# Extra matmuls on the tensor engine in the counting steps of the edge sort

A Trainium2 kernel in raw Bass, reviewed for correctness before it was run.

## The reference

~~~python
import numpy as np
import jax
import jax.numpy as jnp
def _softmax(x, axis=-1):
    return jax.nn.softmax(x, axis=axis)
def _gelu(x):
    return jax.nn.gelu(x, approximate=True)
def _silu(x):
    return jax.nn.silu(x)
def _sigmoid(x):
    return jax.nn.sigmoid(x)
def _layernorm(x, axis=-1, eps=1e-05):
    m = jnp.mean(x, axis=axis, keepdims=True)
    v = jnp.var(x, axis=axis, keepdims=True)
    return (x - m) / jnp.sqrt(v + eps)
def _scatter_add(tgt, idx, src, axis=0):
    return tgt.at[idx].add(src)
def _segment_sum(src, seg, n):
    return jax.ops.segment_sum(src, seg, n)
kernel_name = 'mk_gnn_resnorm_d4_gnn_r8_561e7b'
def setup_inputs(seed: int=0):
    np.random.seed(seed)
    _w = jnp.asarray
    def _rec_inputs():
        import jax
        import jax.numpy as jnp
        _gk = jax.random.key(seed)
        x = -0.0009044 + 1 * jax.random.normal(jax.random.fold_in(_gk, 1), (12500, 16), jnp.float32)
        _s = jax.random.randint(jax.random.fold_in(_gk, 2), (200000,), 0, 12500, jnp.int32)
        _d = jax.random.randint(jax.random.fold_in(_gk, 3), (200000,), 0, 12500, jnp.int32)
        _loop = jnp.arange(12500, dtype=jnp.int32)
        src = jnp.concatenate([_s, _d, _loop])
        dst = jnp.concatenate([_d, _s, _loop])
        _o = jnp.argsort(dst, stable=True)
        src = src[_o]
        dst = dst[_o]
        edge_attr_16 = -0.00010739 + 0.99994 * jax.random.normal(jax.random.fold_in(_gk, 12), (412500, 16), jnp.float32)
        edge_type_8 = jax.random.randint(jax.random.fold_in(_gk, 14), (412500,), 0, 8, jnp.int32)
        return (x, src, dst, edge_attr_16, edge_type_8)
    x, src, dst, edge_attr_16, edge_type_8 = _rec_inputs()
    def _L0_gnn_setup():
        import jax, jax.numpy as jnp
        import numpy as np
        N_NODES = 12500
        N_EDGES = 125000
        MSG_DIM = 16
        HID_DIM = 16
        N_EDGE_TYPE = 8
        key = jax.random.key(seed)
        ks = jax.random.split(key, 9)
        features = jax.random.normal(ks[0], (N_NODES, HID_DIM), dtype=jnp.float32)
        edge_src = jax.random.randint(ks[1], (N_EDGES,), 0, N_NODES, dtype=jnp.int32)
        edge_dst = jax.random.randint(ks[2], (N_EDGES,), 0, N_NODES, dtype=jnp.int32)
        edge_type = jax.random.randint(ks[3], (N_EDGES,), 0, N_EDGE_TYPE, dtype=jnp.int32)
        edge_emb = jax.random.normal(ks[4], (N_EDGE_TYPE, MSG_DIM * HID_DIM), dtype=jnp.float32) * 0.1
        s = 1.0 / np.sqrt(HID_DIM)
        w_ih = jax.random.uniform(ks[5], (3 * HID_DIM, MSG_DIM), minval=-s, maxval=s, dtype=jnp.float32)
        w_hh = jax.random.uniform(ks[6], (3 * HID_DIM, HID_DIM), minval=-s, maxval=s, dtype=jnp.float32)
        b_ih = jax.random.uniform(ks[7], (3 * HID_DIM,), minval=-s, maxval=s, dtype=jnp.float32)
        b_hh = jax.random.uniform(ks[8], (3 * HID_DIM,), minval=-s, maxval=s, dtype=jnp.float32)
        return {'features': features, 'edge_src': edge_src, 'edge_dst': edge_dst, 'edge_type': edge_type, 'edge_emb': edge_emb, 'w_ih': w_ih, 'w_hh': w_hh, 'b_ih': b_ih, 'b_hh': b_hh}
    _L0_gnn_all = _L0_gnn_setup()
    _L0_gnn_in = {k: v for k, v in _L0_gnn_all.items() if k in ('edge_emb', 'w_ih', 'w_hh', 'b_ih', 'b_hh')}
    del _L0_gnn_all
    def _L1_gnn_setup():
        import jax, jax.numpy as jnp
        import numpy as np
        IN_FEATS = 16
        OUT_FEATS = 16
        EDGE_FEATS = 16
        N_NODES = 6250
        N_EDGES = 100000
        key = jax.random.key(seed)
        k = jax.random.split(key, 7)
        feat = jax.random.normal(k[0], (N_NODES, IN_FEATS), dtype=jnp.float32)
        efeat = jax.random.normal(k[1], (N_EDGES, EDGE_FEATS), dtype=jnp.float32)
        We = jax.random.normal(k[2], (EDGE_FEATS, IN_FEATS * OUT_FEATS), dtype=jnp.float32) * 0.1
        be = jax.random.normal(k[3], (IN_FEATS * OUT_FEATS,), dtype=jnp.float32) * 0.1
        bias = jax.random.normal(k[4], (OUT_FEATS,), dtype=jnp.float32) * 0.1
        src = jax.random.randint(k[5], (N_EDGES,), 0, N_NODES, dtype=jnp.int64 if jax.config.jax_enable_x64 else jnp.int32)
        dst = jnp.sort(jax.random.randint(k[6], (N_EDGES,), 0, N_NODES, dtype=jnp.int64 if jax.config.jax_enable_x64 else jnp.int32))
        return {'feat': feat, 'efeat': efeat, 'We': We, 'be': be, 'bias': bias, 'src': src, 'dst': dst, 'num_nodes': N_NODES}
    _L1_gnn_all = _L1_gnn_setup()
    _L1_gnn_in = {k: v for k, v in _L1_gnn_all.items() if k in ('We', 'be', 'bias')}
    del _L1_gnn_all
    def _L2_gnn_setup():
        import jax, jax.numpy as jnp
        import numpy as np
        NUM_ENTITIES = 12500
        NUM_RELATIONS = 8
        NUM_CLASSES = 16
        HIDDEN = 16
        NUM_EDGES = 400000
        def rgcn_conv(x, src, dst, edge_type, W, root, bias):
            num_nodes = x.shape[0]
            x_src = x[src]
            msg = jnp.zeros((src.shape[0], W.shape[2]), x.dtype)
            for r in range(NUM_RELATIONS):
                msg = msg + jnp.where((edge_type == r)[:, None], x_src @ W[r], jnp.zeros((), x.dtype))
            cnt = jnp.zeros((num_nodes, NUM_RELATIONS), x.dtype).at[dst, edge_type].add(1.0)
            norm = 1.0 / jnp.maximum(cnt[dst, edge_type], 1.0)
            agg = jax.ops.segment_sum(msg * norm[:, None], dst, num_segments=num_nodes)
            return agg + x @ root + bias
        key = jax.random.key(seed)
        ks = jax.random.split(key, 9)
        s = 1.0 / np.sqrt(HIDDEN)
        edge_index = jax.random.randint(ks[0], (2, NUM_EDGES), 0, NUM_ENTITIES, dtype=jnp.int32)
        edge_type = jax.random.randint(ks[1], (NUM_EDGES,), 0, NUM_RELATIONS, dtype=jnp.int32)
        return {'embed': jax.random.normal(ks[2], (NUM_ENTITIES, HIDDEN), jnp.float32), 'W1': jax.random.normal(ks[3], (NUM_RELATIONS, HIDDEN, HIDDEN), jnp.float32) * s, 'root1': jax.random.normal(ks[4], (HIDDEN, HIDDEN), jnp.float32) * s, 'b1': jnp.zeros((HIDDEN,), jnp.float32), 'W2': jax.random.normal(ks[5], (NUM_RELATIONS, HIDDEN, NUM_CLASSES), jnp.float32) * s, 'root2': jax.random.normal(ks[6], (HIDDEN, NUM_CLASSES), jnp.float32) * s, 'b2': jnp.zeros((NUM_CLASSES,), jnp.float32), 'edge_index': edge_index, 'edge_type': edge_type}
    _L2_gnn_all = _L2_gnn_setup()
    _L2_gnn_in = {k: v for k, v in _L2_gnn_all.items() if k in ('W1', 'root1', 'b1', 'W2', 'root2', 'b2')}
    del _L2_gnn_all
    def _L3_gnn_setup():
        import jax, jax.numpy as jnp
        import numpy as np
        STALK_DIM = 16
        N_NODES = 6250
        N_EDGES = 50000
        HIDDEN = 64
        key = jax.random.key(seed)
        k1, k2, k3, k4 = jax.random.split(key, 4)
        d = STALK_DIM
        x = jax.random.normal(k1, (N_NODES, d), dtype=jnp.float32)
        edge_index = jax.random.randint(k2, (2, N_EDGES), 0, N_NODES, dtype=jnp.int64)
        W1 = jax.random.normal(k3, (HIDDEN, 2 * d), dtype=jnp.float32) * (1.0 / np.sqrt(2 * d))
        b1 = jnp.zeros((HIDDEN,), dtype=jnp.float32)
        W2 = jax.random.normal(k4, (d, HIDDEN), dtype=jnp.float32) * (1.0 / np.sqrt(HIDDEN))
        b2 = jnp.zeros((d,), dtype=jnp.float32)
        return {'x': x, 'edge_index': edge_index, 'W1': W1, 'b1': b1, 'W2': W2, 'b2': b2}
    _L3_gnn_all = _L3_gnn_setup()
    _L3_gnn_in = {k: v for k, v in _L3_gnn_all.items() if k in ('W1', 'b1', 'W2', 'b2')}
    del _L3_gnn_all
    return {'x': x, 'src': src, 'dst': dst, 'edge_attr_16': edge_attr_16, 'edge_type_8': edge_type_8, 'L0_gnn_edge_emb': _L0_gnn_in['edge_emb'], 'L0_gnn_w_ih': _L0_gnn_in['w_ih'], 'L0_gnn_w_hh': _L0_gnn_in['w_hh'], 'L0_gnn_b_ih': _L0_gnn_in['b_ih'], 'L0_gnn_b_hh': _L0_gnn_in['b_hh'], 'L1_gnn_We': _L1_gnn_in['We'], 'L1_gnn_be': _L1_gnn_in['be'], 'L1_gnn_bias': _L1_gnn_in['bias'], 'L2_gnn_W1': _L2_gnn_in['W1'], 'L2_gnn_root1': _L2_gnn_in['root1'], 'L2_gnn_b1': _L2_gnn_in['b1'], 'L2_gnn_W2': _L2_gnn_in['W2'], 'L2_gnn_root2': _L2_gnn_in['root2'], 'L2_gnn_b2': _L2_gnn_in['b2'], 'L3_gnn_W1': _L3_gnn_in['W1'], 'L3_gnn_b1': _L3_gnn_in['b1'], 'L3_gnn_W2': _L3_gnn_in['W2'], 'L3_gnn_b2': _L3_gnn_in['b2']}
def reference(x, src, dst, edge_attr_16, edge_type_8, L0_gnn_edge_emb, L0_gnn_w_ih, L0_gnn_w_hh, L0_gnn_b_ih, L0_gnn_b_hh, L1_gnn_We, L1_gnn_be, L1_gnn_bias, L2_gnn_W1, L2_gnn_root1, L2_gnn_b1, L2_gnn_W2, L2_gnn_root2, L2_gnn_b2, L3_gnn_W1, L3_gnn_b1, L3_gnn_W2, L3_gnn_b2):
    import jax
    import jax.numpy as jnp
    def _L0_gnn_ref(features, edge_src, edge_dst, edge_type, edge_emb, w_ih, w_hh, b_ih, b_hh):
        import jax, jax.numpy as jnp
        import numpy as np
        N_NODES = 12500
        N_EDGES = 125000
        MSG_DIM = 16
        HID_DIM = 16
        N_EDGE_TYPE = 8
        n_nodes = features.shape[0]
        A = edge_emb[edge_type].reshape(-1, MSG_DIM, HID_DIM)
        h_src = features[edge_src]
        msg = jnp.einsum('emh,eh->em', A, h_src)
        m = jax.ops.segment_sum(msg, edge_dst, num_segments=n_nodes)
        gi = m @ w_ih.T + b_ih
        gh = features @ w_hh.T + b_hh
        i_r, i_z, i_n = jnp.split(gi, 3, axis=-1)
        h_r, h_z, h_n = jnp.split(gh, 3, axis=-1)
        r = jax.nn.sigmoid(i_r + h_r)
        z = jax.nn.sigmoid(i_z + h_z)
        n = jnp.tanh(i_n + r * h_n)
        h_new = (1.0 - z) * n + z * features
        return h_new
    def _L1_gnn_ref(feat, efeat, We, be, bias, src, dst, num_nodes):
        import jax, jax.numpy as jnp
        import numpy as np
        IN_FEATS = 16
        OUT_FEATS = 16
        EDGE_FEATS = 16
        N_NODES = 6250
        N_EDGES = 100000
        w = (efeat @ We + be).reshape(-1, IN_FEATS, OUT_FEATS)
        m = jnp.einsum('ei,eio->eo', feat[src], w)
        neigh = jax.ops.segment_sum(m, dst, num_segments=num_nodes)
        return neigh + feat + bias
    def _L2_gnn_ref(embed, W1, root1, b1, W2, root2, b2, edge_index, edge_type):
        import jax, jax.numpy as jnp
        import numpy as np
        NUM_ENTITIES = 12500
        NUM_RELATIONS = 8
        NUM_CLASSES = 16
        HIDDEN = 16
        NUM_EDGES = 400000
        def rgcn_conv(x, src, dst, edge_type, W, root, bias):
            num_nodes = x.shape[0]
            x_src = x[src]
            msg = jnp.zeros((src.shape[0], W.shape[2]), x.dtype)
            for r in range(NUM_RELATIONS):
                msg = msg + jnp.where((edge_type == r)[:, None], x_src @ W[r], jnp.zeros((), x.dtype))
            cnt = jnp.zeros((num_nodes, NUM_RELATIONS), x.dtype).at[dst, edge_type].add(1.0)
            norm = 1.0 / jnp.maximum(cnt[dst, edge_type], 1.0)
            agg = jax.ops.segment_sum(msg * norm[:, None], dst, num_segments=num_nodes)
            return agg + x @ root + bias
        src, dst = (edge_index[0], edge_index[1])
        h = rgcn_conv(embed, src, dst, edge_type, W1, root1, b1)
        h = jax.nn.relu(h)
        h = rgcn_conv(h, src, dst, edge_type, W2, root2, b2)
        return jax.nn.log_softmax(h, axis=1)
    def _L3_gnn_ref(x, edge_index, W1, b1, W2, b2):
        import jax, jax.numpy as jnp
        import numpy as np
        STALK_DIM = 16
        N_NODES = 6250
        N_EDGES = 50000
        HIDDEN = 64
        d = x.shape[1]
        n = x.shape[0]
        src, dst = (edge_index[0], edge_index[1])
        xs, xd = (x[src], x[dst])
        def reflection(a, b):
            h = jax.nn.relu(jnp.concatenate([a, b], axis=1) @ W1.T + b1)
            return h @ W2.T + b2
        def householder(v):
            vn = v / jnp.maximum(jnp.linalg.norm(v, axis=1, keepdims=True), 1e-12)
            return jnp.eye(d, dtype=v.dtype)[None] - 2.0 * vn[:, :, None] * vn[:, None, :]
        F_s = householder(reflection(xs, xd))
        F_d = householder(reflection(xd, xs))
        L_sd = -jnp.einsum('eki,ekj->eij', F_s, F_d)
        ones_e = jnp.ones(src.shape[0], dtype=x.dtype)
        deg = jnp.zeros(n, dtype=x.dtype).at[src].add(ones_e).at[dst].add(ones_e)
        deg_inv_sqrt = 1.0 / jnp.sqrt(jnp.maximum(deg, 1e-05))
        coef = deg_inv_sqrt[src] * deg_inv_sqrt[dst]
        msg_s = coef[:, None] * jnp.einsum('eij,ej->ei', L_sd, xd)
        msg_d = coef[:, None] * jnp.einsum('eji,ej->ei', L_sd, xs)
        out = x - jnp.zeros_like(x).at[src].add(msg_s) - jnp.zeros_like(x).at[dst].add(msg_d)
        return jax.nn.relu(out)
    edge_index = jnp.stack([src, dst])
    x = _layernorm(x + _L0_gnn_ref(x, src, dst, edge_type_8, L0_gnn_edge_emb, L0_gnn_w_ih, L0_gnn_w_hh, L0_gnn_b_ih, L0_gnn_b_hh), axis=-1)
    x = _layernorm(x + _L1_gnn_ref(x, edge_attr_16, L1_gnn_We, L1_gnn_be, L1_gnn_bias, src, dst, 12500), axis=-1)
    x = _layernorm(x + _L2_gnn_ref(x, L2_gnn_W1, L2_gnn_root1, L2_gnn_b1, L2_gnn_W2, L2_gnn_root2, L2_gnn_b2, edge_index, edge_type_8), axis=-1)
    x = _layernorm(x + _L3_gnn_ref(x, edge_index, L3_gnn_W1, L3_gnn_b1, L3_gnn_W2, L3_gnn_b2), axis=-1)
    return x
_drawn_inputs = setup_inputs
def setup_inputs(seed=0):
    import zlib
    import numpy as np
    out = dict(_drawn_inputs(seed))
    spreads = {'L2_gnn_b1': (0.0, 0.1),
     'L2_gnn_b2': (0.0, 0.1),
     'L3_gnn_b1': (0.0, 0.399),
     'L3_gnn_b2': (0.0, 0.34)}
    factors = {'L1_gnn_bias': 3.838}
    for name, (base, spread) in spreads.items():
        noise = np.random.default_rng([zlib.crc32(name.encode()), seed]).standard_normal(out[name].shape)
        drawn = base * np.exp(spread * noise) if base else spread * noise
        out[name] = jnp.asarray(drawn.astype(out[name].dtype))
    for name, factor in factors.items():
        out[name] = (out[name] * factor).astype(out[name].dtype)
    return out
~~~

## The kernel before

This version passed the check below.

Parts that the change does not touch are left out, as marked.

~~~python
from contextlib import ExitStack, contextmanager
import concourse.bass as bass
import concourse.mybir as mybir
import numpy as np
F32, I32, BF16 = mybir.dt.float32, mybir.dt.int32, mybir.dt.bfloat16
F16, F8, I16 = mybir.dt.float16, mybir.dt.float8e4, mybir.dt.int16
ALU = mybir.AluOpType
ACT = mybir.ActivationFunctionType
AX = mybir.AxisListType
P = 128
N_NODES = 12500
N_EDGES = 412500
D = 16
TYPES = 8
BLOCKS = -(-N_NODES // P)
NODE_PAD = BLOCKS * P
JUNK = NODE_PAD - 1
LAST_NODES = N_NODES - (BLOCKS - 1) * P
REAL_TILES = -(-N_EDGES // P)
LOAD_GROUPS = -(-REAL_TILES // P)
TILES = LOAD_GROUPS * P
LAST_FULL = N_EDGES // P - (LOAD_GROUPS - 1) * P
LAST_EDGES = N_EDGES % P
G = 4
Q = 4
QUADS = -(-BLOCKS // Q)
C = 5
SPARE = 3
FIFTH = 3277
RING = 8
ATTR_TILES = TILES
GROUP = 320
GROUPS = N_NODES // GROUP
SELF = GROUPS
NT = GROUPS + 1
BATCH = 10
BATCHES = NT // BATCH
SPREAD = 3
HOTS = GROUPS * SPREAD + 1
SLOTS = QUADS * P * NT
TRASH = SLOTS + TILES * P
RW = D + 5
ST_SEL = HOTS * P
ST_KIND = ST_SEL + NT * P
ST_CODE = ST_KIND + NT * 8
ST_SELT = ST_CODE + NT * 4
ST_BYTES = ST_SELT + NT * P
NOWHERE = 1000000.0
ATTR_SHARE = 18
SORT_SHARE = 15
LOCAL = 4095
T_BIG = 4096.0
ONES = 2
XW = D + ONES
AW = D + 1
X3W = 20
HID = 64
EPS = 1e-5
EVEN = "the count is even, and the loop goes by twos"
assert all(n * FIFTH >> 14 == n // C for n in range(TILES + C)) and (TILES + C) * FIFTH < 1 << 24
BOUNDED = "a block's range ends with the last tile, and a step or two of pads follow"
def memory(nc, ctx):
    m = type("Memory", (), {})()
    m.dma_sem = lambda name: ctx.enter_context(nc.semaphore(name))
    sb = lambda name, shape, dt=F32: ctx.enter_context(nc.sbuf_tensor(name, shape, dt))
# ... lines 66 to 70 left out
    m.ident = sb("ident", [P, P])
    m.ident_b = sb("ident_b", [P, P], BF16)
    m.ident_h = sb("ident_h", [P, P], F16)
    m.upper = sb("upper", [P, P])
    m.upper_b = sb("upper_b", [P, P], BF16)
    m.ones_b = sb("ones_b", [P, P], BF16)
    m.lower = sb("lower", [P, P])
# ... lines 78 to 107 left out
def memory_after_sort(nc, ctx, m):
    sb = lambda name, shape, dt=F32: ctx.enter_context(nc.sbuf_tensor(name, shape, dt))
# ... lines 110 to 115 left out
def stage_semaphores(nc, prefix):
    with ExitStack() as ctx:
        used = []
        def sem(name):
            used.append(ctx.enter_context(nc.semaphore(f"{prefix}_{name}")))
# ... lines 121 to 127 left out
def load_and_constants(nc, m, e, a, tables, rec, spills):
    with ExitStack() as ctx:
        sb = lambda name, shape, dt=F32: ctx.enter_context(nc.sbuf_tensor(name, shape, dt))
        pb = lambda name, shape: ctx.enter_context(nc.psum_tensor(name, shape, F32))
# ... lines 132 to 168 left out
        with nc.Block() as block:
# ... lines 170 to 301 left out
            def _(dve):
# ... lines 303 to 329 left out
                dve.wait_ge(consts_made, 4)
                v.tensor_copy(m.ident_b[:, :], m.ident[:, :])
                wide = [P, BLOCKS, LOAD_GROUPS]
                per_tile = lambda t: t[:, :].unsqueeze(1).to_broadcast(wide)
# ... lines 334 to 405 left out
                link(v.tensor_scalar(e.key[:, :], ia, float(P * NT), None, ALU.mult))
                link(v.tensor_tensor(e.key[:, :], e.key[:, :], fa[:, :], ALU.add))
                link(v.tensor_scalar(fa[:, :], e.fields[:, :, 1], float(N_NODES), NOWHERE, ALU.is_ge, ALU.mult))
                link(v.tensor_tensor(e.key[:, :], e.key[:, :], fa[:, :], ALU.add))
                link(v.tensor_copy(m.ident_h[:, :], m.ident[:, :]))
                link(v.tensor_copy(m.upper_b[:, :], m.upper[:, :]))
                v.memset(m.ones_b[:, :], 1.0)
def sort_pass(nc, m, e, attr, rec, lines, stream, tail):
    with ExitStack() as ctx:
        sb = lambda n, shape, dt=F32: ctx.enter_context(nc.sbuf_tensor(f"sort_{n}", shape, dt))
        pb = lambda n, shape: ctx.enter_context(nc.psum_tensor(f"sort_{n}", shape, F32))
        sem = ctx.enter_context(stage_semaphores(nc, "sort"))
        ring = sb("ring", [P, RING, Q, C, RW])
        idx = sb("idx", [P, RING, Q, C], I32)
        keys = sb("keys", [P, RING, Q, C])
        key_bias = sb("key_bias", [P, QUADS, Q])
        hot_all = sb("hot", [P, 2, 2, Q // 2 * (C + 1) * NT], BF16)
        hots_of = hot_all.rearrange("p a w (q c g) -> p a w q c g", q=Q // 2, c=C + 1)
        row_first = sb("row_first", [P, QUADS])
        row = sb("row", [P, NT])
        base = sb("base", [P, Q, NT])
        before = sb("before", [P, Q, C, NT])
        rank, off, inside, here, slot, away, part, whole, over = (
            sb(n, [P, Q, C]) for n in ("rank", "off", "inside", "here", "slot", "away", "part", "whole", "over"))
        late_wide = sb("late", [P, Q * (C + 1)], BF16)
        late_of = late_wide.rearrange("p (q c) -> p q c", q=Q)
        late = late_of[:, :, 0:C]
        late_base = sb("late_base", [P, Q])
        none = sb("none", [P, Q, C], I32)
        trash = sb("trash", [P, Q, C])
        recb = sb("recb", [P, 2, NT, RW])
        cols = sb("cols", [P, 2, 2, 3, NT], F16)
        square = sb("square", [P, 2, NT])
        cols_t = sb("cols_t", [3 * NT, 2, P], F16)
        rows = [sb(f"rows{h}", [3, NT, 2, P], F16) for h in range(2)]
        window = sb("window", [3, SPREAD + 1, P], F16)
        window_bias = sb("window_bias", [P, SPREAD + 1])
        line_at = sb("line_at", [3, SPREAD + 3])
        made = sb("made", [P, 2, ST_BYTES // 2], BF16)
        spill_f = sb("spill_f", [1, Q])
        spill_i = sb("spill_i", [1, Q], I32)
        spill_sum = [sb(f"spill_sum{k}", [1, Q]) for k in range(2)]
        zero_rec = sb("zero_rec", [P, RW])
        ends_room = m.own48.rearrange("p b k f -> p (b k f)").bitcast(F8)
        sources = sb("sources", [P, 2, 2, SORT_SHARE], BF16)
        lo1 = [ends_room[:, h * SORT_SHARE * P:(h + 1) * SORT_SHARE * P].rearrange("p (t n) -> p t n", n=P) for h in range(2)]
        hi_at = 2 * SORT_SHARE * P
        hi1 = [ends_room[:, hi_at + h * SORT_SHARE * BLOCKS:hi_at + (h + 1) * SORT_SHARE * BLOCKS]
               .rearrange("p (t n) -> p t n", n=BLOCKS) for h in range(2)]
        HALF = Q // 2
        ps_count = pb("ps_count", [P, 2, 2, 512])
        ps_sums = ps_count[:, :, :, 0:HALF * (C + 1) * NT].rearrange("p a w (q c g) -> p a w q c g", q=HALF, c=C + 1)
        ps_before = ps_sums[:, :, :, :, 0:C, :]
        ps_total = ps_sums[:, :, :, :, C, :]
        ps_late_all = pb("ps_late", [P, 512])
        ps_cols = ps_late_all[0:3 * NT, P:3 * P].rearrange("p (w n) -> p w n", w=2)
        ps_late_sums = ps_late_all[:, 0:Q * (C + 1)].rearrange("p (q c) -> p q c", q=Q)
        ps_late = ps_late_sums[:, :, 0:C]
        ps_late_total = ps_late_sums[:, :, C]
        ps_rows = pb("ps_rows", [P, 2, 4, P])
        ps_hist = pb("ps_hist", [P, 512])
        hist = ps_hist[:, 0:BLOCKS]
        row_banks = [ps_rows.rearrange("p w k n -> p (w k) n")]
        row_banks += [ps_count[:, a, :, :].rearrange("p w (k n) -> p (w k) n", n=P) for a in range(2)]
        (keys_ready, fields_ready, idx_ready, scattered, hot_made, counted, taken, late_made, late_counted, step,
         rows_ready, rows_taken, codes_made, built, passed, sp_passed, base_made, ring_made, spill_made,
         dve_passed, pe_passed, act_passed, x_made, squares_made, kinds_made, cols_turned, cols_taken, line_made,
         sources_taken, ends_made, ends_summed, hist_done) = (
            sem(n) for n in (
                "keys_ready", "fields_ready", "idx_ready", "scattered", "hot_made", "counted", "taken", "late_made",
                "late_counted", "step", "rows_ready", "rows_taken", "codes_made", "built", "passed", "sp_passed",
                "base_made", "ring_made", "spill_made", "dve_passed", "pe_passed",
                "act_passed", "x_made", "squares_made", "kinds_made", "cols_turned", "cols_taken", "line_made",
                "sources_taken", "ends_made", "ends_summed", "hist_done"))
        landed = [m.dma_sem(f"sort_landed{k}") for k in range(2)]
        attr_in, rec_in, lines_out, stored, wiped = (
            m.dma_sem(f"sort_{n}") for n in ("attr_in", "rec_in", "lines_out", "stored", "wiped"))
        rows_in = [m.dma_sem(f"sort_rows_in{h}") for h in range(2)]
        LINKS = 14
        READY = 5 + 2 * C + Q
        WIDE = 8
        ROW_GROUPS = NT // WIDE
        SEL_T = SPREAD * ROW_GROUPS
        GROUPS_ALL = SEL_T + ROW_GROUPS
        MIDDLE = SPREAD * P // 2
        def quad_range(eng, n):
            i0 = eng.value_load(m.quad_steps[0:1, bass.ds(n, 1)], min_val=0, max_val=1 << 20)
            i1 = eng.value_load(m.quad_steps[0:1, bass.ds(n + 1, 1)], min_val=1, max_val=1 << 20)
            return i0, i1
        def first_tiles(eng, n):
            return [eng.value_load(m.quad_tile0[0:1, bass.ds(n, 1), q:q + 1].squeeze(1), min_val=0, max_val=REAL_TILES - 1)
                    for q in range(Q)]
        def all_steps(eng):
            i0 = eng.value_load(m.quad_steps[0:1, QUADS:QUADS + 1], min_val=1, max_val=1 << 20)
            i1 = eng.value_load(m.quad_steps[0:1, QUADS + 1:QUADS + 2], min_val=RING, max_val=1 << 20)
            return i0, i1
        def tiles(at, n):
            return bass.ds(nc.s_assert_within(at, 0, TILES - n, skip_runtime_bounds_check_because=BOUNDED), n)
        def local(i, i0):
            return nc.s_assert_within(i - i0, 0, TILES // C, skip_runtime_bounds_check_because=BOUNDED) & LOCAL
        def place_of(i):
            return bass.ds(i & (RING - 1), 1)
        def hots(h):
            return made[:, h, :].bitcast(F8)
        def tiles_of(n):
            w, first = n // ROW_GROUPS, WIDE * (n % ROW_GROUPS)
            return w, first, min(WIDE, (GROUPS if 0 < w < SPREAD else NT) - first)
        def row_bank(n):
            return row_banks[n % len(row_banks)]
        with nc.Block() as block:
            @block.sync
            def _(sp):
                edges = attr.rearrange("(t p) f -> p t f", p=P)
                def load_attrs(n):
                    i0, i1 = quad_range(sp, n)
                    t0 = first_tiles(sp, n)
                    with sp.Fori(i0, i1) as i:
                        sp.wait_ge(attr_in, i * (16 * Q))
                        sp.sem_inc(sp_passed, 1)
                        sp.wait_ge(scattered, i + 1)
                        sp.sem_inc(sp_passed, 1)
                        for q in range(Q):
                            sp.dma_start(ring[:, place_of(i), q, :, 0:D].squeeze(1),
                                         edges[:, tiles(t0[q] + local(i, i0) * C, C), :]).then_inc(attr_in, 16)
                def load_records(b, n, q):
                    sp.wait_ge(rec_in, b * 16)
                    sp.sem_inc(sp_passed, 1)
                    sp.wait_ge(built, b + 1)
                    sp.sem_inc(sp_passed, 1)
                    sp.dma_start(recb[:, q & 1, :, :],
                                 rec[q][0:SLOTS, :].rearrange("(n p j) f -> n p j f", p=P, j=NT)
                                 [bass.ds(n, 1), :, :, :].squeeze(0)).then_inc(rec_in, 16)
                def lay_rows(b, h):
                    sp.wait_ge(cols_taken, b + 1)
                    sp.sem_inc(sp_passed, 1)
                    sp.wait_ge(rows_ready, b * GROUPS_ALL + GROUPS_ALL)
                    sp.sem_inc(sp_passed, 1)
                    sp.dma_start(lines[h].rearrange("r j w n -> (r j) w n"), cols_t[:, :, :]).then_inc(lines_out, 16)
                    sp.wait_ge(lines_out, b * 16 + 16)
                    sp.sem_inc(sp_passed, 1)
                    sp.dma_start(rows[h][0:3, :, :, :], lines[h]).then_inc(rows_in[h], 16)
                def store(b, h):
                    sp.wait_ge(built, b + 1 + 2)
                    sp.sem_inc(sp_passed, 1)
                    sp.wait_ge(rows_taken, b * GROUPS_ALL + GROUPS_ALL + 2)
                    sp.sem_inc(sp_passed, 1)
                    sp.wait_ge(stored, b * 32 + 64)
                    sp.sem_inc(sp_passed, 1)
                    sp.dma_start(stream[bass.ds(b, 1), :, :].squeeze(0), made[:, h, 0:ST_CODE // 2]).then_inc(stored, 16)
                    sp.dma_start(tail[bass.ds(b, 1), :, :].squeeze(0), made[:, h, ST_CODE // 2:]).then_inc(stored, 16)
                def move_blocks(n, blocks):
                    _, i1 = quad_range(sp, n)
                    sp.wait_ge(scattered, i1 + RING)
                    sp.sem_inc(sp_passed, 1)
                    load_records(n * Q, n, 0)
                    load_records(n * Q + 1, n, 1)
                    lay_rows(n * Q, 0)
                    for q in range(blocks):
                        if q + 1 < blocks:
                            lay_rows(n * Q + q + 1, (q + 1) & 1)
                        if q + 2 < blocks:
                            load_records(n * Q + q + 2, n, q + 2)
                        store(n * Q + q, q & 1)
                sp.sem_inc(stored, 64)
                sp.wait_ge(ring_made, READY)
                load_attrs(0)
                with sp.Fori(0, QUADS - 1) as n:
                    load_attrs(n + 1)
                    move_blocks(n, Q)
                i0, i1 = all_steps(sp)
                with sp.Fori(i0, i1) as i:
# ... lines 577 to 619 left out
                act.wait_ge(ring_made, READY)
                def make_keys(n, i, tile, t0):
                    for q in range(Q):
                        last = nc.scalar.activation(keys[:, place_of(i), q, :].squeeze(1), e.key[:, tiles(t0[q] + tile, C)],
                                                    ACT.Identity, bias=key_bias[:, bass.ds(n, 1), q:q + 1].squeeze(1))
                    last.then_inc(keys_ready, 1)
                def prepare(n):
                    i0, i1 = quad_range(act, n)
                    t0 = first_tiles(act, n)
                    act.wait_ge(scattered, i0 + 1)
                    if not isinstance(n, int):
                        act.wait_ge(hot_made, i0 + n)
                    make_keys(n, i0, 0, t0)
                    with act.Fori(i0, i1) as i:
                        for q in range(Q):
                            now = tiles(t0[q] + local(i, i0) * C, C)
                            last = nc.scalar.copy(ring[:, place_of(i), q, :, D + 1:D + 5].squeeze(1), e.fields[:, now, :])
                        last.then_inc(fields_ready, 1)
                        act.wait_ge(scattered, i + 2)
                        make_keys(n, i + 1, local(i + 1, i0) * C, t0)
                def pads():
                    i0, i1 = all_steps(act)
                    with act.Fori(i0, i1) as i:
                        act.wait_ge(scattered, i + 1)
                        nc.scalar.copy(ring[:, place_of(i), 0, :, D + 1:D + 5].squeeze(1), e.fields[:, 0:C, :]).then_inc(fields_ready, 1)
                def take_cols(b):
                    act.wait_ge(cols_turned, b + 3)
                    act.wait_ge(lines_out, b * 16)
                    nc.scalar.copy(cols_t[:, :, :], ps_cols).then_inc(cols_taken, 1)
                def take_rows(b, h):
                    act.wait_ge(stored, b * 32 + 32)
                    act.sem_inc(act_passed, 1)
                    now = hots(h)
                    by_window = now[:, 0:GROUPS * SPREAD * P].rearrange("p (j k n) -> p j k n", k=SPREAD, n=P)
                    for n in range(GROUPS_ALL):
                        w, first, count = tiles_of(n)
                        act.wait_ge(rows_ready, b * GROUPS_ALL + (n + 1 + 2 * GROUPS_ALL))
                        act.sem_inc(act_passed, 1)
                        if n < SEL_T and first + count == NT:
                            nc.scalar.activation(now[:, (HOTS - 1) * P:HOTS * P], row_bank(n)[:, count - 1, :], ACT.Relu,
                                                 bias=window_bias[:, w:w + 1], saturate=False)
                            count -= 1
                        if n < SEL_T:
                            out = by_window[:, first:first + count, w, :]
                        else:
                            at = ST_SELT + first * P
                            out = now[:, at:at + WIDE * P].rearrange("p (k n) -> p k n", n=P)
                        nc.scalar.activation(out, row_bank(n)[:, 0:count, :], ACT.Relu, bias=window_bias[:, w:w + 1],
                                             saturate=False).then_inc(rows_taken, 1)
                prepare(0)
                with act.Fori(0, QUADS - 1) as n:
                    prepare(n + 1)
                    take_cols(n * Q)
                    for q in range(Q):
                        if q + 1 < Q:
                            take_cols(n * Q + q + 1)
                        take_rows(n * Q + q, q & 1)
                pads()
                take_cols((QUADS - 1) * Q)
                for b in range((QUADS - 1) * Q, BLOCKS):
                    if b + 1 < BLOCKS:
                        take_cols(b + 1)
                    take_rows(b, b & 1)
            @block.tensor
            def _(pe):
                mm = nc.tensor.matmul
                def count(a):
                    now = bass.ds(a & 1, 1)
                    pe.wait_ge(hot_made, a + 1)
                    pe.wait_ge(taken, a + 1)
                    for w in range(2):
                        mm(ps_count[:, now, w, 0:HALF * (C + 1) * NT].squeeze(1), m.upper_b[:, :],
                           hot_all[:, now, w, :].squeeze(1), start=True, stop=False, skip_group_check=True)
                        for d in range(1, C + 1):
                            last = mm(ps_sums[:, now, w, :, d:C + 1, :].squeeze(1), m.ones_b[:, :],
                                      hots_of[:, now, w, :, 0:C + 1 - d, :].squeeze(1), start=False, stop=d == C,
                                      skip_group_check=True)
                    last.then_inc(counted, 1)
                def count_late(i):
                    pe.wait_ge(late_made, i + 1)
                    mm(ps_late_all[:, 0:Q * (C + 1)], m.upper_b[:, :], late_wide[:, :], start=True, stop=False, skip_group_check=True)
                    for d in range(1, C + 1):
                        last = mm(ps_late_sums[:, :, d:C + 1], m.ones_b[:, :], late_of[:, :, 0:C + 1 - d], start=False,
                                  stop=d == C, skip_group_check=True)
                    last.then_inc(late_counted, 1)
                def one_quad(n, b):
                    i0, i1 = quad_range(pe, n)
                    pe.wait_ge(rows_taken, b * GROUPS_ALL + 2)
                    count(i0 + n)
                    with pe.Fori(i0, i1) as i:
                        count(i + n + 1)
                        count_late(i)
                def turn_cols(b, h):
                    pe.wait_ge(codes_made, b + 1)
                    pe.wait_ge(cols_taken, b)
                    for what in range(2):
                        last = mm(ps_cols[:, what, :], cols[:, h, what, :, :].rearrange("p r j -> p (r j)"), m.ident_h[:, :],
                                  start=True, stop=True, skip_group_check=True)
                    last.then_inc(cols_turned, 1)
                def spread(b, h, turns):
                    pe.wait_ge(rows_in[h], turns * 16 + 16)
                    pe.sem_inc(pe_passed, 1)
                    for n in range(GROUPS_ALL):
                        w, first, count = tiles_of(n)
                        what = int(w >= SPREAD)
                        pe.wait_ge(rows_taken, b * GROUPS_ALL + max(n - len(row_banks) + 3, 2))
                        for k in range(0, count, 4):
                            end = min(count, k + 4)
                            last = mm(row_bank(n)[:, k:end, :], window[:, w, :], rows[h][:, first + k:first + end, what, :],
                                      start=True, stop=True)
                        last.then_inc(rows_ready, 1)
                def count_sources(b, h):
                    pe.wait_ge(ends_made, b + 1)
                    pe.sem_inc(pe_passed, 1)
                    for n in range(SORT_SHARE):
                        last = mm(hist, lo1[h][:, n, :], hi1[h][:, n, :], start=False, stop=False, skip_group_check=True)
                    last.then_inc(ends_summed, 1)
                pe.wait_ge(ring_made, READY)
                mm(hist, m.zeros[:, 0:P], m.zeros[:, 0:BLOCKS], start=True, stop=False, skip_group_check=True)
                pe.sem_inc(ends_summed, 2)
                pe.sem_inc(cols_turned, 2)
                pe.sem_inc(rows_ready, 2 * GROUPS_ALL)
                one_quad(0, 0)
                with pe.Fori(0, QUADS - 1) as n:
                    one_quad(n + 1, n * Q)
                    turn_cols(n * Q, 0)
                    for q in range(Q):
                        if q + 1 < Q:
                            turn_cols(n * Q + q + 1, (q + 1) & 1)
                        spread(n * Q + q, q & 1, n * (Q // 2) + (q >> 1))
                        count_sources(n * Q + q, q & 1)
                turn_cols((QUADS - 1) * Q, 0)
                for b in range((QUADS - 1) * Q, BLOCKS):
                    if b + 1 < BLOCKS:
                        turn_cols(b + 1, (b + 1) & 1)
                    spread(b, b & 1, b >> 1)
                    count_sources(b, b & 1)
                mm(hist, m.zeros[:, 0:P], m.zeros[:, 0:BLOCKS], start=False, stop=True, skip_group_check=True)\
                    .then_inc(hist_done, 1)
            @block.vector
            def _(dve):
                v = nc.vector
                v.memset(hot_all[:, :, :, :], 0.0)
                v.memset(late_wide[:, :], 0.0)
                v.memset(ring[:, :, :, :, :], 1.0).then_inc(ring_made, 1)
                v.memset(late_base[:, :], float(SLOTS)).then_inc(ring_made, 1)
                v.memset(zero_rec[:, :], 0.0).then_inc(ring_made, 1)
                for c in range(C):
                    spare = SPARE - 1 if c == C - 1 else c & 1
                    for made_of in (trash, none):
                        v.tensor_scalar(made_of[:, :, c], m.trash_row[:, :].to_broadcast([P, Q]), float(spare * P), None,
                                        ALU.add).then_inc(ring_made, 1)
                v.tensor_scalar(row_first[:, :], m.first[:, 0:QUADS], float(NT), None, ALU.mult).then_inc(ring_made, 1)
                for q in range(Q):
                    v.tensor_scalar(key_bias[:, :, q], m.minus_first[:, 0:QUADS], 3.0 * NT, -float(q * P * NT), ALU.mult, ALU.add)\
                        .then_inc(ring_made, 1)
                laid = [0]
                def link(ins):
                    laid[0] += 1
                    ins.then_inc(line_made, 1)
                    dve.wait_ge(line_made, laid[0])
                starts = [1.0 - MIDDLE + w * P for w in range(SPREAD)] + [0.0]
                for w, start in enumerate(starts):
                    v.tensor_scalar(line_at[:, w:w + 1], m.ident[0:3, 2:3], 2.0 * start, None, ALU.mult)
                    link(v.tensor_scalar(window_bias[:, w:w + 1], m.node[:, 0:1], start, None, ALU.add))
                link(v.tensor_tensor(window_bias[:, :], window_bias[:, :], window_bias[:, :], ALU.mult))
                v.tensor_scalar(window_bias[:, :], window_bias[:, :], -1.0, 1.0, ALU.mult, ALU.add)
                v.tensor_scalar(line_at[:, SPREAD + 2:SPREAD + 3], m.ident[0:3, 2:3], 2.0, None, ALU.mult)
                link(v.tensor_tensor(line_at[:, SPREAD + 1:SPREAD + 2], m.ident[0:3, 0:1], m.ident[0:3, 1:2], ALU.add))
                link(v.tensor_tensor(line_at[:, 0:SPREAD + 1], line_at[:, 0:SPREAD + 1],
                                     line_at[:, SPREAD + 1:SPREAD + 2].to_broadcast([3, SPREAD + 1]), ALU.subtract))
# ... lines 791 to 956 left out
def spill_pass(nc, m, name, rec, table, sums, wide, by_attr):
    cols = wide * D + (0 if by_attr else TYPES)
    with ExitStack() as ctx:
        sb = lambda n, shape, dt=F32: ctx.enter_context(nc.sbuf_tensor(f"{name}_{n}", shape, dt))
        pb = lambda n, shape: ctx.enter_context(nc.psum_tensor(f"{name}_{n}", shape, F32))
# ... lines 962 to 1057 left out
def kind_pass(nc, m, name, stream, spilled, layer, by_count=None, count=False, weights=(), width=D):
# ... lines 1059 to 1061 left out
    with ExitStack() as ctx:
        sb = lambda n, shape, dt=F32: ctx.enter_context(nc.sbuf_tensor(f"{name}_{n}", shape, dt))
        pb = lambda n, shape: ctx.enter_context(nc.psum_tensor(f"{name}_{n}", shape, F32))
# ... lines 1065 to 1277 left out
def attr_pass(nc, m, name, stream, rec, spilled, weights):
# ... lines 1279 to 1281 left out
    with ExitStack() as ctx:
        sb = lambda n, shape, dt=F32: ctx.enter_context(nc.sbuf_tensor(f"{name}_{n}", shape, dt))
        pb = lambda n, shape: ctx.enter_context(nc.psum_tensor(f"{name}_{n}", shape, F32))
# ... lines 1285 to 1313 left out
        with nc.Block() as block:
# ... lines 1315 to 1348 left out
            def _(pe):
                mm = nc.tensor.matmul
                def histogram(b, h):
                    pe.wait_ge(hist_made, b + 3)
                    for n in range(share):
                        last = mm(hist[:, :], ends1[h][:, n, BLOCKS:], ends1[h][:, n, 0:BLOCKS], start=False, stop=False,
                                  skip_group_check=True)
                    last.then_inc(hist_summed, 1)
                def gather(b, q, h):
# ... lines 1358 to 1391 left out
                pe.sem_inc(added, 2)
                mm(hist[:, :], m.zeros[:, 0:P], m.zeros[:, 0:BLOCKS], start=True, stop=False, skip_group_check=True)
                pe.wait_ge(st_in[0], 32)
                gather(0, 0, 0)
# ... lines 1396 to 1412 left out
                mm(hist[:, :], m.zeros[:, 0:P], m.zeros[:, 0:BLOCKS], start=False, stop=True,
                   skip_group_check=True).then_inc(multiplied, 1)
            @block.scalar
            def _(act):
# ... lines 1417 to 1490 left out
def split_pass(nc, m, name, first=False):
    with ExitStack() as ctx:
        sem = ctx.enter_context(stage_semaphores(nc, name))
        rest = ctx.enter_context(nc.sbuf_tensor(f"{name}_rest", [P, BLOCKS, D], F32))
# ... lines 1495 to 1510 left out
def node_pass(nc, m, name, body, table_out=None):
    with ExitStack() as ctx:
        sb = lambda n, shape, dt=F32: ctx.enter_context(nc.sbuf_tensor(f"{name}_{n}", shape, dt))
# ... lines 1514 to 1556 left out
def relu_pass(nc, m, table_out):
    h_ready, h_out = m.dma_sem("h_ready"), m.dma_sem("h_out")
    with nc.sbuf_tensor("h_keep", [P, BLOCKS, D], F32) as keep, nc.Block() as block:
# ... lines 1560 to 1570 left out
def degree_pass(nc, m, table3):
    with ExitStack() as ctx:
# ... lines 1573 to 1575 left out
        t = ctx.enter_context(nc.sbuf_tensor("degree_t", [P, BLOCKS], F32))
# ... lines 1577 to 1599 left out
def spill_sheaf_pass(nc, m, rec, table, sums):
    with ExitStack() as ctx:
        sb = lambda n, shape, dt=F32: ctx.enter_context(nc.sbuf_tensor(f"x4_{n}", shape, dt))
        pb = lambda n, shape: ctx.enter_context(nc.psum_tensor(f"x4_{n}", shape, F32))
# ... lines 1604 to 1636 left out
        LINKS = 17
# ... lines 1638 to 1754 left out
def slot_sheaf_pass(nc, m, stream, tail):
    K3 = 3 * (D + 1)
    BT = 8
    NB = NT // BT
    SUB = 4
    NS = NT // SUB
    SET = (0, 1, 2, 0, 1)
    with ExitStack() as ctx:
        sb = lambda n, shape, dt=F32: ctx.enter_context(nc.sbuf_tensor(f"sheaf_{n}", shape, dt))
        pb = lambda n, shape: ctx.enter_context(nc.psum_tensor(f"sheaf_{n}", shape, F32))
# ... lines 1765 to 1812 left out
        LINKS = 10
        PARTS = 17
# ... lines 1815 to 1820 left out
        with nc.Block() as block:
# ... lines 1822 to 1935 left out
            def _(pe):
                mm = nc.tensor.matmul
                def turn(s_all, s):
# ... lines 1939 to 1943 left out
                    mm(ps_xt[0:2 * K3, :], own_side[:, 0:2 * K3], hots(by_dst[q])[:, first * P:(first + SUB) * P],
                       start=True, stop=False, skip_group_check=True)
                    for k in range(SUB):
                        j = s * SUB + k
                        spread = SPREAD if j < GROUPS else 1
                        for c in range(spread):
                            at = (first + k) * SPREAD + c
                            rows = own[:, (5 * j >> 1) + c, :] if j < GROUPS else own_side[:, K3:3 * K3]
                            last = mm(ps_xt[0:2 * K3, k * P:(k + 1) * P], rows, now[:, at * P:(at + 1) * P], start=False,
                                      stop=c == spread - 1, skip_group_check=True)
                    last.then_inc(turned, 1)
                def hidden(s_all, k):
# ... lines 1956 to 1967 left out
                def reflect(s_all, s, n):
                    pe.wait_ge(hid_ready, s_all + 1)
                    if not s & 1:
                        pe.wait_ge(v_taken, n)
                        mm(ps_v, m.ones_b[0:3, :], bias8[0:3, :, :].rearrange("p k c -> p (k c)"), start=True, stop=False,
                           skip_group_check=True)
                    for c in range(SUB):
                        at = ((s & 1) * SUB + c) * 2 * D
                        last = mm(ps_v[:, at:at + 2 * D], hid[s & 1][:, c * P:(c + 1) * P], m.w3v[:, :], start=False, stop=True,
                                  skip_group_check=True)
                    last.then_inc(hid_read, 1)
                def scatter(n, q, b):
# ... lines 1980 to 1982 left out
                    if q == 0:
                        pe.wait_ge(finished, b + 1)
                        mm(acc_bank[:, 0:6 * D], m.zeros[:, 0:P], m.zeros[:, 0:6 * D], start=True, stop=False,
                           skip_group_check=True)
                    pe.sem_inc(pe_passed, 1)
                    parts, now_t = msg3[SET[q]], hot_t[SET[q]]
                    for c in range(BT):
                        j = q * BT + c
                        mm(acc, now[:, c * P:(c + 1) * P], parts[:, :, c, 0, :], start=False, stop=False,
                           skip_group_check=True)
                        if j == SELF:
                            last = mm(acc, now[:, c * P:(c + 1) * P], parts[:, :, c, 0, :], start=False,
                                      stop=True, skip_group_check=True)
                        else:
                            for r in range(SPREAD):
                                for p in range(3):
                                    last = mm(src_sums((5 * j >> 1) + r), now_t[:, c, r * P:(r + 1) * P],
                                              parts[:, p, c, 1, :], start=False, stop=False, skip_group_check=True)
                    last.then_inc(summed, 1)
                def all_sums(start):
                    for n, bank in enumerate(by_src + [acc_bank]):
                        for c in range(2):
                            last = mm(bank[:, c * 256:(c + 1) * 256], m.zeros[:, 0:P], m.zeros[:, 0:256], start=start, stop=not start,
                                      skip_group_check=True)
                    last.then_inc(closed, 1)
                pe.sem_inc(xt_read, 2)
# ... lines 2009 to 2159 left out
def last_nodes(nc, m, sums, out):
    with ExitStack() as ctx:
        part = [ctx.enter_context(nc.sbuf_tensor(f"part{k}", [P, BLOCKS, D], F32)) for k in range(2)]
# ... lines 2163 to 2221 left out
def gnn_kernel(nc, a, out):
    dram = lambda name, shape, dt=F32: nc.dram_tensor(name, shape, dt, kind="Internal").ap()
# ... lines 2224 to 2231 left out
    with ExitStack() as ctx:
        m = memory(nc, ctx)
        with ExitStack() as edges:
            e = type("EdgeKeys", (), {})()
            e.key = edges.enter_context(nc.sbuf_tensor("key", [P, TILES], F32))
            e.fields = edges.enter_context(nc.sbuf_tensor("fields", [P, TILES, 4], I16))
# ... lines 2238 to 2260 left out
def kernel(**inputs):
# ... lines 2262 to 2276 left out
    for n, value in host.items():
        arrays[f"in_{n}"] = value
        a[n] = nc.dram_tensor(f"in_{n}", value.shape, mybir.dt.from_np(value.dtype), kind="ExternalInput").ap()
    out = nc.dram_tensor("out_nodes", (N_NODES, D), F32, kind="ExternalOutput").ap()
# ... lines 2281 to 2284 left out
~~~

## The change

The sort's counting loop gives the tensor engine short bursts of work separated by waits on the vector engine, so the array's clock tends to fall back to its idle rate. The change adds `PUSH = 12` bf16 128x128x128 matmuls after each `count_late`, to keep the array busy and its clock up. Their product goes to the last 128 columns of `ps_rows`, which the counting phase does not use. The `late_counted` increment is issued before them, so the vector engine can start on its result while they run.

~~~diff
--- before.py
+++ after.py
@@ -487,8 +487,9 @@
         ROW_GROUPS = NT // WIDE
         SEL_T = SPREAD * ROW_GROUPS
         GROUPS_ALL = SEL_T + ROW_GROUPS
         MIDDLE = SPREAD * P // 2
+        PUSH = 12
         def quad_range(eng, n):
             i0 = eng.value_load(m.quad_steps[0:1, bass.ds(n, 1)], min_val=0, max_val=1 << 20)
             i1 = eng.value_load(m.quad_steps[0:1, bass.ds(n + 1, 1)], min_val=1, max_val=1 << 20)
             return i0, i1
@@ -701,8 +702,10 @@
                     for d in range(1, C + 1):
                         last = mm(ps_late_sums[:, :, d:C + 1], m.ones_b[:, :], late_of[:, :, 0:C + 1 - d], start=False,
                                   stop=d == C, skip_group_check=True)
                     last.then_inc(late_counted, 1)
+                    for _ in range(PUSH):
+                        mm(ps_rows[:, 1, 3, :], m.upper_b[:, :], m.ident_b[:, :], start=True, stop=True, skip_group_check=True)
                 def one_quad(n, b):
                     i0, i1 = quad_range(pe, n)
                     pe.wait_ge(rows_taken, b * GROUPS_ALL + 2)
                     count(i0 + n)
~~~

## The check

The check is the build for the chip, then a run in the instruction-level simulator with its race detector on. The run must end, and the outputs must be finite and agree with the reference within bounds. The ways it can end:

A. it passes
B. a data race: two accesses to the same memory (SBUF, PSUM or DRAM) that nothing orders, a PSUM bank conflict among them
C. a semaphore race: a wait that different increments can meet, or an increment or clear that is not ordered with a wait and can change what the wait sees
D. deadlock or hang: instructions wait on each other for ever, whether the build finds the cycle, the simulator stops, or the run times out
E. NaN or inf turns up in an output or on the way
F. wrong values: finite, but they differ from the reference by more than the check allows
G. a read of memory that was never written or still holds another tile's data, or an access out of bounds
H. the build refuses the kernel: no space, an operand or instruction that the hardware rules do not allow, or a check of the builder such as low-precision accumulation
I. the chip stops the program with an error

## The review, before the run

The added matmuls write `ps_rows[:, 1, 3, :]` and signal nothing. The main risk is that this PSUM is not free scratch. It is tile 7 of `row_banks[0]`, which `spread` fills and ScalarE drains in `take_rows`.

**Earlier reads against the new writes.** GROUPS = 39, NT = 40, ROW_GROUPS = 5, SEL_T = 15 and GROUPS_ALL = 20. With three row banks, bank 0 serves n = 0, 3, ..., 18 of every block.
- `one_quad(n + 1, n * Q)` begins with `pe.wait_ge(rows_taken, b * GROUPS_ALL + 2)`, where b = n * Q. ScalarE adds 20 per block through `.then_inc(rows_taken, 1)`.
- The offset of 2 matches the one in `store` and `spread`. Its initial increment lies in omitted lines, but the version that passed already depends on it.
- When the wait passes, every read of blocks 0 to b-1 is done, n = 18 of block b-1 included. `count` already relies on this wait, because it overwrites row banks 1 and 2 through `ps_count`.
- `one_quad(0, 0)` runs before any `spread`, so no read can be pending.

**ScalarE during the loop.** While PE runs `one_quad(n + 1, ...)`, ScalarE is in `prepare(n + 1)`, which touches only SBUF, such as `keys`, `e.key`, `ring` and `e.fields`. It may go on to `take_cols`, which reads `ps_late_all`, another bank. `take_rows` for block n * Q waits on `rows_ready`, which only a later `spread` raises. So nothing else uses this bank during the burst, and no bank collision arises.

**New writes against later reads.** `spread` follows on the same engine and writes with `start=True, stop=True`, so it overwrites. The Trainium skill's PSUM page says that matmuls complete in program order, so `rows_ready` on a later matmul covers the burst. The existing code needs the same property: only the last matmul of a group increments.
- For n = 9 the count is 7, so `spread` leaves tile 7 stale. ScalarE reads only `0:7` there.
- The separate read of `count - 1` happens only at n = 4, which is bank 1.

**Bits and zero region.** `ps_rows` is 2 x 4 x 128 fp32, exactly two banks, and the target is columns 384 to 511 of the second. As the skill's PSUM page describes, `start=True` clears the bits of that one bank. The open groups are elsewhere: `hist` stays open through the whole sort but in `ps_hist`, and the late sums are in `ps_late_all`. The allocations of 4 + 1 + 2 + 1 banks make eight, and the change allocates nothing.

**Operands.** `m.upper_b` and `m.ident_b` are [128, 128] BF16, the output is fp32 [128, 128], and N = 128 fits one bank. `m.ident_b` is written in `load_and_constants` by `v.tensor_copy(m.ident_b[:, :], m.ident[:, :])` with no increment. `m.ones_b` is also written there without one and `count` already reads it, so the end of that block orders both. All values are finite, and nothing visible in the sort writes either operand.

**Semaphores and progress.** `last` still names the final late matmul when `late_counted` is incremented, and the burst does not rebind it. No count changes, and the burst waits on nothing, so no cycle can form. It only delays the next `count` or `turn_cols`.

**Same-address writes.** Twelve unread overwrites come from one in-order engine. The kernel already rewrites PSUM from PE with no semaphore between, as in the `hist` accumulation.

**Numerics.** No consumer ever reads the product, so the results do not change.

**Least trust.** The weakest point is the choice of `ps_rows` as scratch, since the omitted VectorE lines could read it. All 20 `rows_taken` increments per block come from ScalarE, and VectorE has its own count, late and hist banks, so such a read is unlikely.

Chances: A 0.93, B 0.03, C 0.005, D 0.005, E 0.003, F 0.01, G 0.005, H 0.01, I 0.002.

Forecast: A

## The result

The version passed the check. It also gave the right result on a Trainium2 chip.

## An earlier try

An earlier version of this change failed with a data race:

~~~text
PsumBankConflict: PSUM bank conflict (core 0): DVE READ(sort_ps_late) and the earlier PE WRITE(sort_ps_late) both use PSUM bank 4, partitions 0-31, and nothing orders them: the earlier instruction is PE instruction #127 and engine DVE is only synchronized with PE instructions through #115. Two engines may not access one 2048-byte PSUM bank within the same 32-partition quadrant at the same time, reads included and whether or not their bytes overlap (here partitions 0-127 on PE and 0-127 on DVE): the bank is one single-ported RAM per partition and the hardware does not arbitrate. On trn2 the NEFF runs to completion and NRT reports TRAINIUM_NC_ERROR_TYPE_PSUM_COLLISION (NRT_EXEC_COMPLETED_WITH_ERR, code 1004), a colliding read can return corrupted data and a colliding Activation or DVE write is mostly dropped; measured for every pairing of a PE write, an Activation read or write and a DVE read or write in one block, clean across quadrants and across banks. Order the two with a semaphore wait, or put them on different banks. (neuron-cc's scheduler fences such pairs, in a pass concourse does not run; Tile serializes the accesses to each PSUM bank.)
[cut]
~~~

From that version to this one:

~~~diff
--- before.py
+++ after.py
@@ -698,19 +698,19 @@
                     last.then_inc(counted, 1)
                 def count_late(i):
                     pe.wait_ge(late_made, i + 1)
                     mm(ps_late_all[:, 0:Q * (C + 1)], m.upper_b[:, :], late_wide[:, :], start=True, stop=False, skip_group_check=True)
                     for d in range(1, C + 1):
                         last = mm(ps_late_sums[:, :, d:C + 1], m.ones_b[:, :], late_of[:, :, 0:C + 1 - d], start=False,
                                   stop=d == C, skip_group_check=True)
                     last.then_inc(late_counted, 1)
                     for _ in range(PUSH):
-                        mm(ps_late_all[:, 3 * P:4 * P], m.upper_b[:, :], m.ident_b[:, :], start=True, stop=True, skip_group_check=True)
+                        mm(ps_rows[:, 1, 3, :], m.upper_b[:, :], m.ident_b[:, :], start=True, stop=True, skip_group_check=True)
                 def one_quad(n, b):
                     i0, i1 = quad_range(pe, n)
                     pe.wait_ge(rows_taken, b * GROUPS_ALL + 2)
                     count(i0 + n)
                     with pe.Fori(i0, i1) as i:
                         count(i + n + 1)
                         count_late(i)
                 def turn_cols(b, h):
                     pe.wait_ge(codes_made, b + 1)
~~~

## Which parts matter

Each of these was run through the same check:

- the change without its part at lines 705 to 705 (from `def one_quad(n, b):`) of the kernel before: passed the check

## Why

The burst carries no semaphore, so it depends wholly on the ordering that surrounds it. What decides the outcome is which PSUM bank it writes. The earlier try shows this: it differed in one operand.

**The earlier try.** The burst wrote `ps_late_all[:, 3 * P:4 * P]`. VectorE reads the late sums from columns 0 to 23 of the same 512-column tensor, which is one bank. `last.then_inc(late_counted, 1)` stands before the burst, so VectorE may start reading while the twelve matmuls are still to run. The message names `sort_ps_late`, bank 4, with a PE write #127 and DVE synchronized only through #115. The gap of 12 equals `PUSH`, which fits #115 being the matmul that carries the increment and #127 the last of the burst. Disjoint columns gave no cover, because the message says a conflict exists "whether or not their bytes overlap".

**The bank used now.** `ps_rows` is [128, 2, 4, 128] fp32, two banks, and the burst writes columns 384 to 511 of the second. VectorE's late read and PE's burst are now on different banks, so the early increment does no harm.

**Earlier readers of that bank.** ScalarE reads it in `take_rows`, as part of row bank 0. `one_quad` begins with `pe.wait_ge(rows_taken, b * GROUPS_ALL + 2)`. GROUPS_ALL is 20, and `take_rows` adds 20 per block. The 2 is an initial credit: `spread` waits for `b * 20 + max(n, 2)`, while only n - 2 reads of the current block need to be done before bank n % 3 is used again. With b = n * Q, every read of blocks 0 to b - 1 is finished before `count` or the burst runs. The wait already protected row banks 1 and 2, which lie in `ps_count`, and it covers bank 0 equally.

**Later readers.** The next reads need `rows_ready` from `spread`, which PE issues after `one_quad` returns. The first `spread` group, n = 0, has 8 tiles and overwrites tile 7 with `start=True`. ScalarE therefore never reads the product of the burst.

**Bits and open sums.** `start=True` clears the written-bits of the burst's own bank. The group that stays open through the sort, `hist`, is in `ps_hist`. Putting the burst there would clear the bits of the running sum, and the next `count_sources` matmul would overwrite where it should add (not run).

**Operands.** `m.upper_b` and `m.ident_b` are bf16 [128, 128] and both are written in `load_and_constants`. The pass closes initialisation and dtype.

**The run with a part left out.** Without the burst, only the unused constant `PUSH` remains, and that version passes. It shows that the burst is not needed for correct results, and nothing more.

**Not settled.** Most of the sort's VectorE code is left out above, so whether VectorE touches `ps_rows` cannot be read here; the race detector's silence shows only that it makes no unordered access to that memory in the run. No timing is shown, so whether the burst raises the array's clock or shortens the sort is not known.

## On a chip

This version also gave the right result on a Trainium2 chip, so little about correctness stays open on the inputs tried. What stays open is the gain: the Trainium skill's TensorE page describes a clock gate that opens with sustained PE activity, but no measured time is shown.

## The review in hindsight

The forecast was right. The deciding step was taking `ps_rows` as a live buffer, not as scratch, and closing it from both sides. Before the burst stands `pe.wait_ge(rows_taken, b * GROUPS_ALL + 2)`, counted as 20 per block with a credit of 2. After it comes `spread`, whose `rows_ready` ScalarE must wait for before it reads again. Both were worked out with numbers.

Two places are loose. The review says that ScalarE "may go on to `take_cols`, which reads `ps_late_all`" during the burst. In fact `act.wait_ge(cols_turned, b + 3)` needs b + 1 turns beyond PE's initial 2, and `turn_cols(n * Q, 0)` follows `one_quad` in PE's order, so ScalarE is blocked there. The conclusion stands.

The review also treats `ps_late_all` mainly as a matter of written-bits and of ScalarE, and mentions VectorE's late bank only in passing. It does not spell out that `late_counted`, issued before the burst, releases VectorE onto that bank while the burst runs. The earlier try failed on exactly that pair. Saying so would have explained why another bank is needed at all.

## What to carry to other kernels

When filler matmuls are added after a semaphore increment, list the engines which that increment releases and the banks they may read or write before another wait orders them behind the filler: the filler must write none of those banks within the same 32-partition quadrants, free columns or not. If the filler goes into a buffer that is idle in this phase, count the wait that ends its earlier reads and find the write that replaces the filler before the next read. Keep a filler with `start=True` out of any bank that holds an open accumulation within the 32-partition quadrants that the filler writes.
